# Finer-grained pipelining of the row-length normalisation that produces the fourth gather table, shared between ScalarE and VectorE

A Trainium2 kernel in raw Bass, reviewed for correctness before it was run.

## The reference

~~~python
import numpy as np
import jax
import jax.numpy as jnp
def _softmax(x, axis=-1):
    return jax.nn.softmax(x, axis=axis)
def _gelu(x):
    return jax.nn.gelu(x, approximate=True)
def _silu(x):
    return jax.nn.silu(x)
def _sigmoid(x):
    return jax.nn.sigmoid(x)
def _layernorm(x, axis=-1, eps=1e-05):
    m = jnp.mean(x, axis=axis, keepdims=True)
    v = jnp.var(x, axis=axis, keepdims=True)
    return (x - m) / jnp.sqrt(v + eps)
def _scatter_add(tgt, idx, src, axis=0):
    return tgt.at[idx].add(src)
def _segment_sum(src, seg, n):
    return jax.ops.segment_sum(src, seg, n)
kernel_name = 'mk_gnn_ffn_d2_gnn_r8_1ed52c'
def setup_inputs(seed: int=0):
    np.random.seed(seed)
    _w = jnp.asarray
    def _rec_inputs():
        import jax
        import jax.numpy as jnp
        _gk = jax.random.key(seed)
        x = -0.0003713 + 1 * jax.random.normal(jax.random.fold_in(_gk, 1), (6250, 256), jnp.float32)
        _s = jax.random.randint(jax.random.fold_in(_gk, 2), (50000,), 0, 6250, jnp.int32)
        _d = jax.random.randint(jax.random.fold_in(_gk, 3), (50000,), 0, 6250, jnp.int32)
        _loop = jnp.arange(6250, dtype=jnp.int32)
        src = jnp.concatenate([_s, _d, _loop])
        dst = jnp.concatenate([_d, _s, _loop])
        _o = jnp.argsort(dst, stable=True)
        src = src[_o]
        dst = dst[_o]
        edge_weight = jax.random.uniform(jax.random.fold_in(_gk, 12), (106250,), jnp.float32, 0.0, 0.999998)
        return (x, src, dst, edge_weight)
    x, src, dst, edge_weight = _rec_inputs()
    def _L0_gnn_setup():
        import jax, jax.numpy as jnp
        import numpy as np
        N_NODES = 6250
        N_EDGES = 37500
        D = 256
        EPS = 1e-12
        def _gcn_layer(x, W, b, src, dst, norm, n_nodes):
            xt = x @ W
            msg = xt[src] * norm[:, None]
            agg = jax.ops.segment_sum(msg, dst, num_segments=n_nodes)
            return jax.nn.relu(agg + b)
        key = jax.random.key(seed)
        ks = jax.random.split(key, 10)
        h5_all = jax.random.normal(ks[0], (N_NODES, D), dtype=jnp.float32)
        edge_index = jax.random.randint(ks[1], (2, N_EDGES), 0, N_NODES, dtype=jnp.int64)
        edge_weight = jax.random.uniform(ks[2], (N_EDGES,), dtype=jnp.float32)
        s = 1.0 / np.sqrt(D)
        W6 = jax.random.normal(ks[3], (D, D), dtype=jnp.float32) * s
        b6 = jnp.zeros((D,), dtype=jnp.float32)
        W7 = jax.random.normal(ks[4], (D, D), dtype=jnp.float32) * s
        b7 = jnp.zeros((D,), dtype=jnp.float32)
        Wp = jax.random.normal(ks[5], (D, D), dtype=jnp.float32) * s
        bp = jnp.zeros((D,), dtype=jnp.float32)
        return {'h5_all': h5_all, 'edge_index': edge_index, 'edge_weight': edge_weight, 'W6': W6, 'b6': b6, 'W7': W7, 'b7': b7, 'Wp': Wp, 'bp': bp}
    _L0_gnn_all = _L0_gnn_setup()
    _L0_gnn_in = {k: v for k, v in _L0_gnn_all.items() if k in ('W6', 'b6', 'W7', 'b7', 'Wp', 'bp')}
    del _L0_gnn_all
    def _L0_ffn_setup():
        import math
        import jax, jax.numpy as jnp
        import numpy as np
        CAPACITY_FACTOR = 1.25
        TOP_K = 2
        LN_EPS = 1e-05
        def _layer_norm(x, gamma, beta):
            mu = jnp.mean(x, axis=-1, keepdims=True)
            var = jnp.var(x, axis=-1, keepdims=True)
            return (x - mu) * jax.lax.rsqrt(var + LN_EPS) * gamma + beta
        key = jax.random.key(seed)
        ks = jax.random.split(key, 4)
        B, S, D, F, E = (8, 512, 256, 512, 8)
        x = jax.random.normal(ks[0], (B, S, D), dtype=jnp.float32)
        Wr = jax.random.normal(ks[1], (D, E), dtype=jnp.float32) / np.sqrt(D)
        br = jnp.zeros((E,), jnp.float32)
        W1 = jax.random.normal(ks[2], (E, D, F), dtype=jnp.float32) / np.sqrt(D)
        b1 = jnp.zeros((E, F), jnp.float32)
        W2 = jax.random.normal(ks[3], (E, F, D), dtype=jnp.float32) / np.sqrt(F)
        b2 = jnp.zeros((E, D), jnp.float32)
        gamma = jnp.ones((D,), jnp.float32)
        beta = jnp.zeros((D,), jnp.float32)
        return {'x': x, 'Wr': Wr, 'br': br, 'W1': W1, 'b1': b1, 'W2': W2, 'b2': b2, 'gamma': gamma, 'beta': beta}
    _L0_ffn_all = _L0_ffn_setup()
    _L0_ffn_in = {k: v for k, v in _L0_ffn_all.items() if k in ('Wr', 'br', 'W1', 'b1', 'W2', 'b2', 'gamma', 'beta')}
    del _L0_ffn_all
    def _L1_gnn_setup():
        import jax, jax.numpy as jnp
        import numpy as np
        N = 1250
        E = 37500
        D = 256
        key = jax.random.key(seed)
        k1, k2, k3, k4 = jax.random.split(key, 4)
        x = jax.random.normal(k1, (N, D), dtype=jnp.float32)
        edge_index = jax.random.randint(k2, (2, E), 0, N, dtype=jnp.int32)
        s = 1.0 / np.sqrt(D)
        W1 = jax.random.uniform(k3, (D, D), jnp.float32, -s, s)
        b1 = jnp.zeros((D,), jnp.float32)
        W2 = jax.random.uniform(k4, (D, D), jnp.float32, -s, s)
        b2 = jnp.zeros((D,), jnp.float32)
        return {'x': x, 'W1': W1, 'b1': b1, 'W2': W2, 'b2': b2, 'edge_index': edge_index}
    _L1_gnn_all = _L1_gnn_setup()
    _L1_gnn_in = {k: v for k, v in _L1_gnn_all.items() if k in ('W1', 'b1', 'W2', 'b2')}
    del _L1_gnn_all
    def _L1_ffn_setup():
        import math
        import jax, jax.numpy as jnp
        import numpy as np
        CAPACITY_FACTOR = 1.25
        key = jax.random.key(seed)
        ks = jax.random.split(key, 5)
        B, L, D, F, E = (8, 1024, 256, 1024, 8)
        h = jax.random.normal(ks[0], (B, L, D), dtype=jnp.float32)
        gate_w = jax.random.normal(ks[1], (D, E), dtype=jnp.float32) * 0.02
        gate_b = jnp.zeros((E,), dtype=jnp.float32)
        w1 = jax.random.normal(ks[2], (E, D, F), dtype=jnp.float32) * (1.0 / math.sqrt(D))
        b1 = jnp.zeros((E, F), dtype=jnp.float32)
        w2 = jax.random.normal(ks[3], (E, F, D), dtype=jnp.float32) * (1.0 / math.sqrt(F))
        b2 = jnp.zeros((E, D), dtype=jnp.float32)
        return {'h': h, 'gate_w': gate_w, 'gate_b': gate_b, 'w1': w1, 'b1': b1, 'w2': w2, 'b2': b2}
    _L1_ffn_all = _L1_ffn_setup()
    _L1_ffn_in = {k: v for k, v in _L1_ffn_all.items() if k in ('gate_w', 'gate_b', 'w1', 'b1', 'w2', 'b2')}
    del _L1_ffn_all
    return {'x': x, 'src': src, 'dst': dst, 'edge_weight': edge_weight, 'L0_gnn_W6': _L0_gnn_in['W6'], 'L0_gnn_b6': _L0_gnn_in['b6'], 'L0_gnn_W7': _L0_gnn_in['W7'], 'L0_gnn_b7': _L0_gnn_in['b7'], 'L0_gnn_Wp': _L0_gnn_in['Wp'], 'L0_gnn_bp': _L0_gnn_in['bp'], 'L0_ffn_Wr': _L0_ffn_in['Wr'], 'L0_ffn_br': _L0_ffn_in['br'], 'L0_ffn_W1': _L0_ffn_in['W1'], 'L0_ffn_b1': _L0_ffn_in['b1'], 'L0_ffn_W2': _L0_ffn_in['W2'], 'L0_ffn_b2': _L0_ffn_in['b2'], 'L0_ffn_gamma': _L0_ffn_in['gamma'], 'L0_ffn_beta': _L0_ffn_in['beta'], 'L1_gnn_W1': _L1_gnn_in['W1'], 'L1_gnn_b1': _L1_gnn_in['b1'], 'L1_gnn_W2': _L1_gnn_in['W2'], 'L1_gnn_b2': _L1_gnn_in['b2'], 'L1_ffn_gate_w': _L1_ffn_in['gate_w'], 'L1_ffn_gate_b': _L1_ffn_in['gate_b'], 'L1_ffn_w1': _L1_ffn_in['w1'], 'L1_ffn_b1': _L1_ffn_in['b1'], 'L1_ffn_w2': _L1_ffn_in['w2'], 'L1_ffn_b2': _L1_ffn_in['b2']}
def reference(x, src, dst, edge_weight, L0_gnn_W6, L0_gnn_b6, L0_gnn_W7, L0_gnn_b7, L0_gnn_Wp, L0_gnn_bp, L0_ffn_Wr, L0_ffn_br, L0_ffn_W1, L0_ffn_b1, L0_ffn_W2, L0_ffn_b2, L0_ffn_gamma, L0_ffn_beta, L1_gnn_W1, L1_gnn_b1, L1_gnn_W2, L1_gnn_b2, L1_ffn_gate_w, L1_ffn_gate_b, L1_ffn_w1, L1_ffn_b1, L1_ffn_w2, L1_ffn_b2):
    import jax
    import jax.numpy as jnp
    def _L0_gnn_ref(h5_all, edge_index, edge_weight, W6, b6, W7, b7, Wp, bp):
        import jax, jax.numpy as jnp
        import numpy as np
        N_NODES = 6250
        N_EDGES = 37500
        D = 256
        EPS = 1e-12
        def _gcn_layer(x, W, b, src, dst, norm, n_nodes):
            xt = x @ W
            msg = xt[src] * norm[:, None]
            agg = jax.ops.segment_sum(msg, dst, num_segments=n_nodes)
            return jax.nn.relu(agg + b)
        src, dst = (edge_index[0], edge_index[1])
        deg_out = jax.ops.segment_sum(edge_weight, src, num_segments=N_NODES)
        deg_in = jax.ops.segment_sum(edge_weight, dst, num_segments=N_NODES)
        norm = edge_weight * jax.lax.rsqrt(deg_out[src] * deg_in[dst] + EPS)
        h6 = _gcn_layer(h5_all, W6, b6, src, dst, norm, N_NODES)
        h7 = _gcn_layer(h6, W7, b7, src, dst, norm, N_NODES)
        out = h7 @ Wp + bp
        return out
    def _L0_ffn_ref(x, Wr, br, W1, b1, W2, b2, gamma, beta):
        import math
        import jax, jax.numpy as jnp
        import numpy as np
        CAPACITY_FACTOR = 1.25
        TOP_K = 2
        LN_EPS = 1e-05
        def _layer_norm(x, gamma, beta):
            mu = jnp.mean(x, axis=-1, keepdims=True)
            var = jnp.var(x, axis=-1, keepdims=True)
            return (x - mu) * jax.lax.rsqrt(var + LN_EPS) * gamma + beta
        B, S, D = x.shape
        E = Wr.shape[1]
        N = B * S
        K = TOP_K
        logits = jnp.mean(x, axis=1) @ Wr + br
        routing_weights = jax.nn.softmax(logits, axis=-1)
        capacity = float(math.ceil(N * CAPACITY_FACTOR / E))
        expected_loads = routing_weights.sum(axis=0) * (N / B)
        scale = jnp.where(expected_loads > capacity, capacity / expected_loads, 1.0)
        routing_weights = jax.nn.softmax(routing_weights * scale, axis=-1)
        rw_tok = jnp.broadcast_to(routing_weights[:, None, :], (B, S, E)).reshape(N, E)
        top_w, top_i = jax.lax.top_k(rw_tok, K)
        top_w = jax.nn.softmax(top_w, axis=-1)
        xf = x.reshape(N, D)
        h = jax.nn.gelu(jnp.einsum('nd,edf->enf', xf, W1) + b1[:, None, :], approximate=False)
        y = jnp.einsum('enf,efd->end', h, W2) + b2[:, None, :]
        w_dense = jnp.zeros((N, E), x.dtype).at[jnp.arange(N)[:, None], top_i].add(top_w)
        out = jnp.einsum('ne,end->nd', w_dense, y).reshape(B, S, D)
        out = _layer_norm(out + x, gamma, beta)
        return out
    def _L1_gnn_ref(x, W1, b1, W2, b2, edge_index):
        import jax, jax.numpy as jnp
        import numpy as np
        N = 1250
        E = 37500
        D = 256
        n = x.shape[0]
        loops = jnp.arange(n, dtype=edge_index.dtype)
        src = jnp.concatenate([edge_index[0], loops])
        dst = jnp.concatenate([edge_index[1], loops])
        deg = jax.ops.segment_sum(jnp.ones(src.shape[0], x.dtype), dst, num_segments=n)
        dinv = jnp.where(deg > 0, jax.lax.rsqrt(jnp.maximum(deg, 1e-12)), 0.0)
        norm = dinv[src] * dinv[dst]
        def gcn_conv(h, W, b):
            m = (h @ W)[src] * norm[:, None]
            return jax.ops.segment_sum(m, dst, num_segments=n) + b
        x1 = gcn_conv(x, W1, b1)
        x1 = x1 / jnp.maximum(jnp.linalg.norm(x1, axis=-1, keepdims=True), 1e-12)
        x2 = gcn_conv(x1, W2, b2)
        return x2 + x
    def _L1_ffn_ref(h, gate_w, gate_b, w1, b1, w2, b2):
        import math
        import jax, jax.numpy as jnp
        import numpy as np
        CAPACITY_FACTOR = 1.25
        B, L, D = h.shape
        E = gate_w.shape[1]
        T = B * L
        C = max(1, math.ceil(CAPACITY_FACTOR * T / E))
        x = h.reshape(T, D)
        logits = x @ gate_w + gate_b
        probs = jax.nn.softmax(logits, axis=-1)
        idx = jnp.argmax(probs, axis=-1)
        prb = jnp.take_along_axis(probs, idx[:, None], axis=1)[:, 0]
        one_hot = jax.nn.one_hot(idx, E, dtype=jnp.float32)
        pos = (jnp.cumsum(one_hot, axis=0) * one_hot).sum(-1).astype(jnp.int32) - 1
        kept = pos < C
        pos_safe = jnp.where(kept, pos, C)
        buf = jnp.zeros((E, C, D), dtype=h.dtype).at[idx, pos_safe].set(x, mode='drop')
        hmid = jax.nn.relu(jnp.einsum('ecd,edf->ecf', buf, w1) + b1[:, None, :])
        ybuf = jnp.einsum('ecf,efd->ecd', hmid, w2) + b2[:, None, :]
        pos_g = jnp.minimum(pos, C - 1)
        y_tok = ybuf[idx, pos_g] * (prb * kept)[:, None]
        y = y_tok.reshape(B, L, D)
        y = jnp.nan_to_num(y, nan=0.0, posinf=10000.0, neginf=-10000.0)
        return y
    edge_index = jnp.stack([src, dst])
    x = x + _L0_gnn_ref(_layernorm(x, axis=-1), edge_index, edge_weight, L0_gnn_W6, L0_gnn_b6, L0_gnn_W7, L0_gnn_b7, L0_gnn_Wp, L0_gnn_bp)
    x = x + _L0_ffn_ref(_layernorm(x, axis=-1)[None], L0_ffn_Wr, L0_ffn_br, L0_ffn_W1, L0_ffn_b1, L0_ffn_W2, L0_ffn_b2, L0_ffn_gamma, L0_ffn_beta)[0]
    x = x + _L1_gnn_ref(_layernorm(x, axis=-1), L1_gnn_W1, L1_gnn_b1, L1_gnn_W2, L1_gnn_b2, edge_index)
    x = x + _L1_ffn_ref(_layernorm(x, axis=-1)[None], L1_ffn_gate_w, L1_ffn_gate_b, L1_ffn_w1, L1_ffn_b1, L1_ffn_w2, L1_ffn_b2)[0]
    return x
_drawn_inputs = setup_inputs
def setup_inputs(seed=0):
    import zlib
    import numpy as np
    out = dict(_drawn_inputs(seed))
    spreads = {'L0_gnn_b6': (0.0, 0.1),
     'L0_gnn_b7': (0.0, 0.1),
     'L0_gnn_bp': (0.0, 0.1),
     'L0_ffn_br': (0.0, 0.1),
     'L0_ffn_b1': (0.0, 0.349),
     'L0_ffn_b2': (0.0, 0.1),
     'L0_ffn_gamma': (1.0, 0.2),
     'L0_ffn_beta': (0.0, 0.1),
     'L1_gnn_b1': (0.0, 0.8),
     'L1_gnn_b2': (0.0, 0.1),
     'L1_ffn_gate_b': (0.0, 0.33),
     'L1_ffn_b1': (0.0, 0.8),
     'L1_ffn_b2': (0.0, 0.8)}
    factors = {'L1_gnn_W1': 7.181, 'L1_gnn_W2': 6.131}
    for name, (base, spread) in spreads.items():
        noise = np.random.default_rng([zlib.crc32(name.encode()), seed]).standard_normal(out[name].shape)
        drawn = base * np.exp(spread * noise) if base else spread * noise
        out[name] = jnp.asarray(drawn.astype(out[name].dtype))
    for name, factor in factors.items():
        out[name] = (out[name] * factor).astype(out[name].dtype)
    return out
~~~

## The kernel before

This version passed the check below.

Parts that the change does not touch are left out, as marked.

~~~python
import concourse.bass as bass
from concourse import mybir
from contextlib import ExitStack
N = 6250
D = 256
NE = 106250
P = 128
NT = -(-N // P)
NP = NT * P
LAST = N - (NT - 1) * P
U = 7
RL = 4 * U
GROUPS = ((0, 2), (2, 4), (4, 5), (5, 6), (6, 7))
NI = NT // U
KC = D // P
ROW1 = D + 4
Q = 4
RS_ = 8
PX = (NT - 1) * D // (Q * ROW1)
ROUND = RS_ + PX
PXT = -(-PX * Q * ROW1 // D)
NB = -(-NE // (P * P))
NC = -(-(-(-NE // P)) // 16) * 16
NGR = NC // Q
AHEAD = 4
BEHIND = 5
W = 64
LOW = 64
HIGH = NP // LOW
NPW = NP + W
HB = 8
NBT = NC // HB
PB = 3
FIRST, LAP = 6, 12
assert FIRST + LAP * NI + 4 + U <= NBT
NG = -(-NE // (P * P)) * P // Q
BK = 4
EC = NB * P
# ... lines 39 to 41 left out
CAP = -(-(5 * N) // (4 * E1))
RB = -(-CAP // P)
LASTR = CAP - (RB - 1) * P
HALF = (CAP + 1) // 2
DUMP = E1 * CAP
CLEAR = -(-DUMP // (16 * P))
GT = U * P
DG = D + E1
EPS_LN = 1e-5
EPS_DEG = 1e-12
# ... lines 52 to 69 left out
def gnn_ffn(nc, x, src, dst, edge_weight, W6, b6, W7, b7, Wp, bp, Wr, br, W1a, b1a, W2a, b2a, gamma, beta,
            G1, g1, G2, g2, gate_w, gate_b, w1, b1, w2, b2, out):
    f32, i32, u32, i16, bf16 = (mybir.dt.float32, mybir.dt.int32, mybir.dt.uint32, mybir.dt.int16, mybir.dt.bfloat16)
    ALU, ACT, AX, ENG = mybir.AluOpType, mybir.ActivationFunctionType, mybir.AxisListType, mybir.EngineType
# ... lines 74 to 77 left out
    tab1 = nc.dram_tensor("tab1", [NP, ROW1], f32).ap()
    tab2 = nc.dram_tensor("tab2", [NP, D], f32).ap()
    tab3 = nc.dram_tensor("tab3", [NP, D], f32).ap()
    tab4 = nc.dram_tensor("tab4", [NP, D], f32).ap()
    slots_x = nc.dram_tensor("slots_x", [DUMP + NP, ROW1], f32).ap()
    before_y = nc.dram_tensor("before_y", [NP, D], f32).ap()
    meta_d = nc.dram_tensor("meta_d", [2, EC], f32).ap()
    degrees_d = nc.dram_tensor("degrees_d", [2, NP], f32).ap()
    tab1_v = tab1.rearrange("(h l) d -> l h d", l=LOW)
    ctx = ExitStack()
    with ctx:
        def sb(name, shape, dt=f32):
            return ctx.enter_context(nc.sbuf_tensor(name, shape, dt))
        def sem(name):
            return ctx.enter_context(nc.semaphore(name))
        X = sb("X", [P, NT * D])
        ACC = sb("ACC", [P, (NT + 1) * D])
        WORK = sb("WORK", [P, 14912])
        SRC = sb("SRC", [P, EC], i32)
        DST = sb("DST", [P, EC])
        EW = sb("EW", [P, EC])
        NRM = sb("NRM", [P, EC])
        XIN = sb("XIN", [P, U * D])
        XT = sb("XT", [P, U * D])
        WA = sb("WA", [P, KC * D])
        WBC = sb("WBC", [P, 2 * KC * D])
        BA = sb("BA", [P, D])
        BB = sb("BB", [P, D])
        BC = sb("BC", [P, D])
        GAM = sb("GAM", [P, D])
        BET = sb("BET", [P, D])
        IDN = sb("IDN", [P, P])
        ONE = sb("ONE", [P, P])
        TRI = sb("TRI", [P, P])
        BASE = sb("BASE", [1, NG], i32)
        EXTRA = sb("EXTRA", [1, NG + 1], i32)
        EWX = sb("EWX", [P, 2 * Q])
        SPOT = sb("SPOT", [1, 2 * NG], i32)
        IDX = sb("IDX", [P, Q], i32)
        IOTA = sb("IOTA", [P, P], i16)
        VALID = sb("VALID", [P, NT])
        MV = sb("MV", [P, NT * 2])
        RS = sb("RS", [P, NT])
        SD = sb("SD", [P, NT])
        DINV = sb("DINV", [P, NT])
# ... lines 123 to 126 left out
        SSQ = sb("SSQ", [P, NT])
        NRV = sb("NRV", [P, NT])
        IDS = sb("IDS", [P, NT], i32)
        IDB = sb("IDB", [P, 2 * RB], i32)
        DIE = sb("DIE", [P, 4 * Q])
        DIX = sb("DIX", [P, Q])
        DRX = sb("DRX", [P, Q])
        PRD = sb("PRD", [P, 4 * Q])
        DRT = sb("DRT", [P, 4 * Q])
        DRI = sb("DRI", [P, 4 * Q])
        B7C = sb("B7C", [P, KC])
        RSD = sb("RSD", [P, NT])
        OPR = sb("OPR", [P, NT])
        NMR = sb("NMR", [P, NT])
        EPSL = sb("EPSL", [P, 1])
        EPSD = sb("EPSD", [P, 1])
        ZERO = sb("ZERO", [P, 1])
        SM = sb("SM", [1, 128])
        EXI = sb("EXI", [1, 4], i32)
        WAB = sb("WAB", [P, 2])
        MNT = sb("MNT", [P, KC])
        WRS = sb("WRS", [P, KC * E0])
        GWS = sb("GWS", [P, KC * E1])
        CNT = sb("CNT", [P, NT])
        FILL = sb("FILL", [P, ROW1])
        GBS = sb("GBS", [P, E1])
        GSUM = sb("GSUM", [P, E1])
        B1S = sb("B1S", [P, 2 * FC0])
        B1L = sb("B1L", [P, E1 * FC1])
        PSA = ctx.enter_context(nc.psum_tensor("PSA", [P, 8 * 512], f32))
        PS = [PSA[:, b * 512:(b + 1) * 512] for b in range(8)]
# ... lines 158 to 165 left out
        E_SRC, E_DST = carve(EC).bitcast(i32), carve(EC).bitcast(i32)
        E_W, E_SF, E_DF, T_I = carve(EC), carve(EC), carve(EC), carve(EC).bitcast(i32)
        TEMP = carve(2 * NB)
        S_HI, S_LO = carve(EC), carve(EC)
        LO, HI, LOWW = (carve(2 * HB * width) for width in (LOW, HIGH, LOW))
        STATS = carve(6 * NT)
        assert at[0] <= (NT + 1) * D
        SETS, SET = NGR // RS_, RS_ * Q * W
        SDG = ACC[:, 0:3 * SET]
        ROWS = [WORK[:, j * ROW1:(j + 1) * ROW1] for j in range(RS_ * Q)]
        DEGO = WORK[:, 0:RS_ * Q * ROW1].rearrange("p (j w) -> p j w", w=ROW1)
        ROWS_X = [X[:, j * ROW1:(j + 1) * ROW1] for j in range(PX * Q)]
        DEGO_X = X[:, 0:PX * Q * ROW1].rearrange("p (j w) -> p j w", w=ROW1)
        DIB = WORK[:, RS_ * Q * ROW1:RS_ * Q * ROW1 + NPW]
        DIB_END = DIB[:, NP:NPW]
        DEGROW = DIB[0:2, :]
        assert RS_ * Q * ROW1 + NPW <= 14912
        WB, WC = WBC[:, 0:KC * D], WBC[:, KC * D:2 * KC * D]
        WG = WBC[:, 0:KC * DG]
        REL = WBC[:, 0:EC]
        DOX = NRM[0:LOW, 0:HIGH * 4]
        SEL = [v[:, k * Q * P:(k + 1) * Q * P] for v, n in ((XIN, 3), (XT, 2)) for k in range(n)]
        SELX = XT[:, 2 * Q * P:3 * Q * P]
        DEGS = XT[:, 3 * Q * P:3 * Q * P + Q * W]
        SELD, PLACES = PS[6][:, 0:Q * W], PS[7][:, 0:P]
        NS = len(SEL)
        assert NS > AHEAD
        META = WORK[:, 3 * U * D:3 * U * D + 2 * EC]
        EWO = XT
        GMIN, GMAX = XIN[:, 0:NG], XIN[:, NG:2 * NG]
        EXF = XIN[0:1, 2 * NG:3 * NG + 1]
        SPT = XIN[0:1, 2 * EC - NG:2 * EC].bitcast(i32)
        INT, PART = XIN[:, 0:EC].bitcast(i32), XT[:, 0:EC]
        TT = WORK[:, 0:2 * U * D]
        TU = WORK[:, 2 * U * D:3 * U * D]
        H7T = [WORK[:, 5376 + k * KC * GT:5376 + (k + 1) * KC * GT] for k in range(2)]
        HID = [XIN, XT]
        RUN, RSM = [XIN[:, k * D:(k + 1) * D] for k in range(2)], XIN[:, 2 * D:2 * D + NT]
        RSL, NEG = XIN[:, 3 * D:3 * D + 1], XIN[:, 3 * D + 1:3 * D + 2]
        SFT = [WORK[:, 8960 + k * KC * GT:8960 + (k + 1) * KC * GT] for k in range(2)]
        FT = [WORK[:, 8960 + k * D:8960 + (k + 1) * D] for k in range(BK)]
        XG = [WORK[:, RS_ * Q * ROW1 + k * D:RS_ * Q * ROW1 + (k + 1) * D] for k in range(2)]
# ... lines 208 to 214 left out
        YS = WORK[:, 9780:9780 + 2 * RB * D]
        W1L = ACC[:, 0:2 * KC * F1]
        W2L = ACC[:, 4096:4096 + 2 * FC1 * D]
        RBF = ACC[:, 8192:8192 + 2 * RB * ROW1]
        B2L = [GAM, BET]
        YV, YC, YE = ([XT[:, (3 * k + n) * D:(3 * k + n + 1) * D] for k in range(2)] for n in range(3))
        YM = XT[:, 6 * D:7 * D].bitcast(i32)
        WGT = MV[:, 0:2 * RB]
        NX = NT * E1
        G0 = 8960 + BK * D
        LG, TA, PA, E8, E8I = (WORK[:, G0 + k * NX:G0 + (k + 1) * NX] for k in range(5))
        MX, SE, PRB, IXF, POS, KEP, SLT, DMP, NIDI, NID, DMN = (
            WORK[:, G0 + 5 * NX + k * 64:G0 + 5 * NX + k * 64 + NT] for k in range(11))
        NY = E1 * (NT + len(GROUPS))
        GY = G0 + 5 * NX + 11 * 64
        OH, CU, CUM = (WORK[:, GY + k * NY:GY + (k + 1) * NY] for k in range(3))
        RESET = [WORK[:, GY + 3 * NY + k * 128:GY + 3 * NY + (k + 1) * 128] for k in range(2)]
        assert GY + 3 * NY + 256 <= 14912
        RING = [WORK[:, u * ROW1:(u + 1) * ROW1] for u in range(RL)]
        RINGS = WORK[:, 0:RL * ROW1].rearrange("p (u d) -> p u d", d=ROW1)
# ... lines 235 to 297 left out
        NU = 2 * FC0 * 2
        NU1 = FC1 * 2
        PARTS = ((0, RB - 1, P), (RB - 1, RB, LASTR))
        def in_x(layer, g):
            return layer == 0 and g < 2 * ROUND and g % ROUND >= RS_
        def turn_of(layer, g):
            n = NGR * layer + g
# ... lines 305 to 326 left out
        def stage(t):
            s = t % (2 * U)
            return TT[:, s * D:(s + 1) * D]
        def sums(t):
            return ACC[:, t * D:(t + 1) * D]
        def turned(n):
# ... lines 333 to 359 left out
        def _(sp):
# ... lines 361 to 377 left out
            def store_table(k, tab):
                for i in range(NI):
                    b = i % 2
                    for u in range(U):
                        t = U * i + u
                        sp.wait_ge(s_put, NT * k + t + 1)
                        sp.dma_start(tab[t * P:(t + 1) * P, 0:D], sums(t) if k >= TAB3 else stage(t)).then_inc(s_st[b], 16)
                    if i:
                        sp.wait_ge(s_st[1 - b], 16 * U * ((4, 3)[1 - b] * k + (i - 1) // 2 + 1))
# ... lines 387 to 448 left out
            store_table(TAB3, tab3)
            store_table(TAB4, tab4)
            def load_expert(e):
                k = e % 2
# ... lines 453 to 481 left out
        def _(po):
# ... lines 483 to 495 left out
            def gather_edges(layer, tab, width):
                for g in range(NGR):
                    m = turn_of(layer, g)
                    if layer == 0 and g == ROUND:
                        po.wait_ge(s_din, 1)
                        po.memset(SDG, 0.0).then_inc(s_sz, 1)
# ... lines 502 to 561 left out
            gather_wide(tab3, D)
            table_stored(TAB4)
            po.iota(NIDI.bitcast(i32), pattern=[[P, NT]], base=0, channel_multiplier=1).then_inc(s_nid, 1)
            po.iota(E8I.bitcast(i32), pattern=[[0, NT], [1, E1]], base=0, channel_multiplier=0).then_inc(s_nid, 1)
# ... lines 566 to 599 left out
        def _(pe):
# ... lines 601 to 610 left out
            for b in range(NBT):
# ... lines 612 to 614 left out
                for j in range(HB):
                    k = b % 2 * HB + j
                    last = pe.matmul(hsrc, LOWW[:, k * LOW:(k + 1) * LOW], HI[:, k * HIGH:(k + 1) * HIGH],
                                     start=(b == 0 and j == 0), stop=(b == NBT - 1 and j == HB - 1))
                last.then_inc(s_hp, 1)
            def degree_sums(into, weights, chosen):
# ... lines 621 to 625 left out
            for g in range(NGR):
                k, n = divmod(g, RS_)
                if not n and k >= 4:
                    pe.wait_ge(s_da, RS_ * (k - 3))
                if not n % 2:
                    pe.wait_ge(s_sd, g // 2 + 1)
                last = degree_sums(PS[1 + k % 4][0:2, n * W:(n + 1) * W], EWO[:, 2 * Q * g:2 * Q * (g + 1)],
# ... lines 633 to 674 left out
            def gate_step(g):
                n, turn = divmod(g, 3)
                if turn == 1 and n < NT + KC:
                    turn_node(n)
                if turn == 2 and 2 <= n < NT + KC + 3:
                    gate_node(n - 2)
            def sum_edges(layer):
# ... lines 682 to 704 left out
            def turn_sums(t, n):
                if t >= turned(n):
                    pe.wait_ge(s_ft, NT * n + t - turned(n) + 1)
                for c in range(KC):
                    last = pe.transpose(slot_f(t, n)[:, c * P:(c + 1) * P], sums(t)[:, c * P:(c + 1) * P], IDN[:, :])
                last.then_inc(s_tt, 1)
            def tile_products(w, used, taken, n):
# ... lines 712 to 772 left out
            def turn_rows(i):
                for u in range(U):
# ... lines 775 to 778 left out
                    for c in range(KC):
                        last = pe.transpose(slot_t(t)[:, c * P:(c + 1) * P],
                                            HID[i % 2][:, u * D + c * P:u * D + (c + 1) * P], IDN[:, :])
                    last.then_inc(s_xtp, 1)
            def up_products(i):
# ... lines 784 to 808 left out
            for i in range(NI):
                if i:
                    turn_rows(i)
                up_products(i)
                if not i:
                    pe.wait_ge(s_fws, 1)
                down_products(i)
            pe.wait_ge(s_od, NT)
            sum_edges(2)
            pe.wait_ge(s_w2, 64)
            tile_products(WA, s_u5, s_a5, 2)
            pe.wait_ge(s_a5, NT)
            sum_edges(3)
            def positions(j):
# ... lines 823 to 884 left out
        def _(ac):
# ... lines 886 to 891 left out
            def deviation_of_batch(i, n):
                ac.wait_ge(s_vb, NI * n + i + 1)
                ac.activation(SD[:, U * i:U * (i + 1)].rearrange("p (t a) -> p t a", a=1),
                              MV[:, 2 * U * i:2 * U * (i + 1)].rearrange("p (t c) -> p t c", c=2)[:, :, 1:2],
                              ACT.Sqrt, bias=EPSL[:, :]).then_inc(s_sb, 1)
            def normalise_first(t):
                if t >= 2 * U and t % U == 0:
                    ac.wait_ge(s_stg, t - U)
                ac.activation(stage(t), X[:, t * D:(t + 1) * D], ACT.Identity, bias=NMR[:, t:t + 1],
                              scale=RS[:, t:t + 1]).then_inc(s_put, 1)
            for b in range(NBT):
                ac.wait_ge(s_hs, b + 1)
                if b >= 2:
                    ac.wait_ge(s_hp, b - 1)
                for j in range(HB - PB):
                    k, c = b % 2 * HB + j, HB * b + j
                    last = ac.activation(LOWW[:, k * LOW:(k + 1) * LOW], LO[:, k * LOW:(k + 1) * LOW], ACT.Copy,
                                         scale=EW[:, c:c + 1])
                last.then_inc(s_hw, 1)
                i, step = divmod(b - FIRST - LAP, LAP)
                if step == 0 and 0 <= i < NI:
                    deviation_of_batch(i, 0)
                i, step = divmod(b - FIRST - LAP - 4, LAP)
                if 0 <= i < NI and step < U:
                    if not step:
                        ac.wait_ge(s_nmx, i + 1)
                    normalise_first(U * i + step)
            ac.wait_ge(s_metad, 32)
            ac.wait_ge(s_hp, NBT)
            ac.activation(ACC[:, 3 * SET:(NT + 1) * D], ZERO[:, :].to_broadcast([P, (NT + 1) * D - 3 * SET]), ACT.Copy)\
                .then_inc(s_sz, 1)
            def roots(g):
                h = slice(Q * (g % 4), Q * (g % 4 + 1))
                ac.wait_ge(s_prd, g + 1)
                ac.activation(DRT[:, h], PRD[:, h], ACT.Sqrt, bias=EPSD[:, :]).then_inc(s_dr, 1)
            def scale_selection(g):
                ac.wait_ge(s_nm, g + 1)
                for j in range(Q):
                    part = SEL[g % NS][:, j * P:(j + 1) * P]
                    last = ac.activation(part, part, ACT.Copy, scale=NRM[:, Q * g + j:Q * g + j + 1])
                last.then_inc(s_scl, 1)
            def copy_turned(into, t, n):
                ac.wait_ge(s_tt, NT * n + t + 1)
                ac.activation(into, by_block(slot_f(t, n)), ACT.Copy).then_inc(s_ft, 1)
            for g in range(3):
                roots(g)
# ... lines 938 to 946 left out
            with ac.If(window_count(ENG.Activation, NG) > 0):
                with ac.Fori(0, NGR) as g:
                    with ac.If(window_count(ENG.Activation, g) > 0):
                        ac.wait_ge(s_rp, ac.snap(turn))
                        ac.activation(DRT[:, 0:Q], PRD[:, 0:Q], ACT.Sqrt, bias=EPSD[:, :]).then_inc(s_rs, 1)
                        ac.reg_add(turn, turn, 1)
                    ac.nop()
                ac.nop()
            ac.wait_ge(s_cnt, 1)
            ac.activation(DINV[:, :], CNT[:, :], ACT.Sqrt).then_inc(s_root, 1)
            for m in range(NT + BK - 1):
                if m < NT:
# ... lines 959 to 966 left out
                if i >= 2:
                    ac.wait_ge(s_stg, NT * TAB2 + U * (i - 1))
                ac.activation(stage(t), TU[:, t % U * D:(t % U + 1) * D], ACT.Relu).then_inc(s_put, 1)
            ac.wait_ge(s_par, 144)
            def copy_batch(i):
# ... lines 972 to 977 left out
            for n in range(4 * NI):
# ... lines 979 to 982 left out
                ac.activation(H7T[i % 2][:, fo * GT + hf * (GT // 2):fo * GT + (hf + 1) * (GT // 2)],
                              PS[n % 3][:, 0:GT // 2], ACT.Relu, bias=B7C[:, fo:fo + 1]).then_inc(s_h7, 1)
                if n % 4 == 3 and i >= 2:
                    deviation_of_batch(i - 2, 1)
                if n % 4 == 3 and 1 <= i < NI - 1:
                    copy_batch(i + 1)
            for i in range(NI - 2, NI):
# ... lines 990 to 992 left out
            ac.wait_ge(s_e1, 2)
            ac.activation(SM[0:1, 48:56], SM[0:1, 40:48], ACT.Exp, bias=SM[0:1, 3:4]).then_inc(s_x1, 1)
            ac.wait_ge(s_e1, 3)
            ac.activation(SM[0:1, 113:114], SM[0:1, 112:113], ACT.Exp).then_inc(s_x1, 1)
            def copy_rows(i):
                for u in range(U):
                    t = U * i + u
                    ac.wait_ge(s_xtp, t + 1)
                    ac.activation(by_block(XT0)[:, :, u * P:(u + 1) * P], by_block(slot_t(t)), ACT.Copy)\
                        .then_inc(s_xt, 1)
            def gelus(i):
                for q in range(NU):
                    fe, hf = q // 2, q % 2
                    ac.wait_ge(s_up, NU * i + q + 1)
                    ac.activation(H0[:, fe * GT + hf * (GT // 2):fe * GT + (hf + 1) * (GT // 2)],
                                  PS[q % 4][:, 0:GT // 2], ACT.Gelu, bias=B1S[:, fe:fe + 1]).then_inc(s_hid, 1)
            def deviation_of_tiles(n, u0, u1):
                ac.wait_ge(s_v7, n)
                ac.activation(NR7[:, u0:u1].rearrange("p (u a) -> p u a", a=1),
                              MV7[:, 2 * u0:2 * u1].rearrange("p (u c) -> p u c", c=2)[:, :, 1:2],
                              ACT.Sqrt, bias=EPSL[:, :]).then_inc(s_d7, 1)
            copy_rows(0)
            ac.wait_ge(s_fw, 64)
            gelus(0)
            for i in range(1, NI):
                copy_rows(i)
                deviation_of_tiles(i, 0, U)
                gelus(i)
                deviation_of_batch(i - 1, 2)
            deviation_of_tiles(NI, 0, BK)
            deviation_of_tiles(NI + 1, BK, U)
            deviation_of_batch(NI - 1, 2)
            for t in range(NT):
                ac.wait_ge(s_xn, t + 1)
                x_t = X[:, t * D:(t + 1) * D]
                ac.activation(x_t, x_t, ACT.Identity, bias=NMR[:, t:t + 1]).then_inc(s_xb, 1)
            def lengths(i):
                for u in range(U):
                    t = U * i + u
                    ac.wait_ge(s_a5, t + 1)
                    last = ac.activation(TU[:, u * D:(u + 1) * D], HID[i % 2][:, u * D:(u + 1) * D], ACT.Square,
                                         accum_out=SSQ[:, t:t + 1])
                last.then_inc(s_sq, 1)
                ac.wait_ge(s_sq, i + 1)
                ac.activation(NRV[:, U * i:U * (i + 1)], SSQ[:, U * i:U * (i + 1)], ACT.Sqrt).then_inc(s_nr, 1)
            def stage_scaled(i):
                ac.wait_ge(s_nrv, i + 1)
                for u in range(U):
                    t = U * i + u
                    ac.activation(sums(t), HID[i % 2][:, u * D:(u + 1) * D], ACT.Copy, scale=NRV[:, t:t + 1])\
                        .then_inc(s_put, 1)
            lengths(0)
            for i in range(NI):
                if i + 1 < NI:
                    lengths(i + 1)
                stage_scaled(i)
            def copy_last(t):
                if t >= BK:
                    ac.wait_ge(s_u6, t - BK + 1)
                copy_turned(by_block(FT[t % BK]), t, 3)
            def normalise(i):
                deviation_of_batch(i, 3)
                ac.wait_ge(s_n6, i + 1)
                if U * i >= RL:
                    ac.wait_ge(s_sct[U * i % RL // U], 16 * U * (U * i // RL))
                for u in range(U):
                    t = U * i + u
                    ac.activation(RING[t % RL][:, 0:D], X[:, t * D:(t + 1) * D], ACT.Identity, bias=NMR[:, t:t + 1],
                                  scale=RS[:, t:t + 1]).then_inc(s_nrm, 1)
            def exponents(j):
                a, b = U * GROUPS[j][0] * E1, U * GROUPS[j][1] * E1
                ac.wait_ge(s_ei, j + 1)
                ac.activation(TA[:, a:b], TA[:, a:b], ACT.Exp).then_inc(s_eo, 1)
            for n in range(NT + KC):
                ac.wait_ge(s_lt, n + 1)
                if n >= 2:
                    ac.wait_ge(s_gate, n - 1)
                ac.activation(XG[n % 2], slot_n(n), ACT.Copy).then_inc(s_lc, 1)
            ac.wait_ge(s_gate, NT + KC + 1)
            ac.activation(LG, PS[6][:, 0:NX], ACT.Copy).then_inc(s_lc, 1)
            for c in range(KC):
                ac.activation(WG[:, c * DG + D:(c + 1) * DG], slot_g(NT + c), ACT.Copy).then_inc(s_lc, 1)
            ac.activation(GSUM[:, :], slot_g(NT + KC), ACT.Copy).then_inc(s_lc, 1)
            for t in range(BK - 1):
                copy_last(t)
            for t in range(NT):
                if t + BK - 1 < NT:
                    copy_last(t + BK - 1)
                for j, (i0, i1) in enumerate(GROUPS):
                    if t == U * i1 + 2:
                        exponents(j)
                if t % U == U - 1:
                    normalise(t // U)
            exponents(len(GROUPS) - 1)
            for e in range(E1):
                for r in range(RB):
                    ac.wait_ge(s_1t, RB * e + r + 1)
                    if e and r == 0:
                        ac.wait_ge(s_1u, NU1 * e)
                    rows = min(P, CAP - r * P)
                    ac.activation(by_block(XT1)[:, :, r * P:r * P + rows],
                                  by_block(PS[r % BK][:, 0:D])[:, :, 0:rows], ACT.Copy)\
                        .then_inc(s_1x, 1)
                if e:
# ... lines 1097 to 1106 left out
        def _(ve):
# ... lines 1108 to 1112 left out
            step = dve.tell
            def slot(v, u):
                return v[:, u * D:(u + 1) * D]
            def moments(i):
# ... lines 1117 to 1179 left out
            for b in range(NBT):
# ... lines 1181 to 1192 left out
                if b in statistics:
                    statistics_of(statistics[b])
                i, turn = divmod(b - FIRST - LAP - 2, LAP)
                if turn == 0 and 0 <= i < NI:
                    scales_of_batch(i)
            ve.wait_ge(s_hp, NBT)
# ... lines 1199 to 1288 left out
            def wide_groups(layer):
                with ve.If(window_count(ENG.DVE, NG) > 0):
                    with ve.Fori(0, NGR) as g:
                        extra = window_count(ENG.DVE, g)
                        with ve.If(extra > 0):
                            base = a_node(first_node(g))
                            chained(ve.tensor_copy(IDX[:, :], edges(SRC, g)))
                            ve.sem_inc(s_ri, 1)
                            if not layer:
                                wide_norms(g, base, extra)
                            chained(ve.tensor_copy(DRX[:, :], edges(DST, g)))
# ... lines 1300 to 1351 left out
            def sum_weighted():
# ... lines 1353 to 1370 left out
                for g in range(NGR):
# ... lines 1372 to 1384 left out
                    if n < NGR:
                        step(degrees_of(DEGS, SELD, window_of(n)))
                        step(place(SEL[n % NS], edges(DST, n)))
                    if not g:
                        ve.wait_ge(s_sz, 2)
                    ve.wait_ge(s_p, g + 1)
# ... lines 1391 to 1421 left out
            def degree_selection(b):
                return ve.tensor_tensor(
                    SDG[:, b % 12 * HB * W:(b % 12 + 1) * HB * W].rearrange("p (j n) -> p j n", n=W),
                    PLACES[:, 0:W].rearrange("p (a n) -> p a n", a=1).to_broadcast([P, HB, W]),
                    by_edge(REL[:, HB * b:HB * (b + 1)]).to_broadcast([P, HB, W]), ALU.is_equal)
            def add_degrees(sums, first):
                nodes = DEGROW[:, bass.ds(first, W)]
                return ve.tensor_tensor(nodes, nodes, sums, ALU.add)
            def wide_degrees():
                with ve.If(window_count(ENG.DVE, NG) > 0):
# ... lines 1432 to 1449 left out
            for g in range(NGR):
                k, n = divmod(g, RS_)
                load_window(g)
                if not n:
                    ve.wait_ge(s_dp, g + RS_)
                if g:
                    ve.wait_ge(s_da, g)
                add_degrees(PS[1 + k % 4][0:2, n * W:(n + 1) * W], window_of(g)).then_inc(s_da, 1)
                if n % 2 and g // 2 + RS_ < NGR // 2:
                    degree_selection(g // 2 + RS_).then_inc(s_sd, 1)
            ve.wait_ge(s_da, NGR)
# ... lines 1461 to 1489 left out
            for t in range(NT):
                ve.wait_ge(s_u2, t + 1)
                if t >= U:
                    ve.wait_ge(s_put, NT * TAB2 + t - U + 1)
                ve.tensor_tensor(TU[:, t % U * D:(t % U + 1) * D], slot_p(t), BA[:, :], ALU.add).then_inc(s_a2, 1)
            def add_bias(t):
                if t < NT:
# ... lines 1497 to 1509 left out
            def add_to_mean(t):
                scale = RSL if t == NT - 1 else RS[:, t:t + 1]
                if t >= 2:
                    ve.wait_ge(s_dv, summed[t - 2])
                run = RUN[t % 2]
                step(ve.scalar_tensor_tensor(run, X[:, t * D:(t + 1) * D], scale, run, ALU.mult, ALU.add))
                summed.append(dve.now())
            def row_stats(t):
# ... lines 1518 to 1524 left out
            for t in range(NT):
                i, u = divmod(t, U)
                ve.wait_ge(s_d3, t + 1)
                x_t = X[:, t * D:(t + 1) * D]
# ... lines 1529 to 1534 left out
                if u == U - 1:
# ... lines 1536 to 1539 left out
                    row_moments(t).then_inc(s_vb, 1)
                if i and not u:
                    scales_of_rows(i - 1)
                if i:
# ... lines 1544 to 1597 left out
            def feed(i):
                for u in range(U):
                    t = U * i + u
                    ve.tensor_scalar(slot(HID[i % 2], u), X[:, t * D:(t + 1) * D], MV[:, 2 * t:2 * t + 1],
                                     RS[:, t:t + 1], ALU.subtract, ALU.mult).then_inc(s_xin, 1)
            feed(0)
# ... lines 1604 to 1622 left out
            def add_biases(i):
                ve.wait_ge(s_xtp, U * (i + 1))
                y, x7 = (v.rearrange("p (u d) -> p u d", d=D) for v in (HID[i % 2][:, :], X[:, U * i * D:U * (i + 1) * D]))
                for v, other in ((y, BC), (x7, BET)):
                    step(ve.tensor_tensor(v, v, other[:, :].rearrange("p (a d) -> p a d", a=1)
                                          .to_broadcast([P, U, D]), ALU.add))
                settle()
            def take(i, u0, u1):
                for u in range(u0, u1):
                    t = U * i + u
                    y = slot(HID[i % 2], u)
                    ve.wait_ge(s_mm, t + 1)
                    ve.tensor_tensor(y, slot_o(t), y, ALU.add).then_inc(s_od, 1)
# ... lines 1636 to 1640 left out
            def finish(i, n, u0, u1):
                ve.wait_ge(s_d7, n)
                step(ve.reciprocal(R7[:, u0:u1], NR7[:, u0:u1]))
                for u in range(u0, u1):
                    y = slot(HID[i % 2], u)
                    last = ve.scalar_tensor_tensor(y, y, MV7[:, 2 * u:2 * u + 1], GAM[:, :], ALU.subtract, ALU.mult)
                step(last)
                settle()
                for u in range(u0, u1):
                    x_t = X[:, (U * i + u) * D:(U * i + u + 1) * D]
                    last = ve.scalar_tensor_tensor(x_t, slot(HID[i % 2], u), R7[:, u:u + 1], x_t, ALU.mult, ALU.add)
                step(last)
                settle()
# ... lines 1654 to 1662 left out
            def stage_third(i):
# ... lines 1664 to 1668 left out
                settle()
                for t in range(U * i, U * (i + 1)):
                    ve.tensor_scalar(sums(t), X[:, t * D:(t + 1) * D], MV[:, 2 * t:2 * t + 1], RSD[:, t:t + 1],
                                     ALU.subtract, ALU.mult).then_inc(s_put, 1)
            add_biases(0)
            for i in range(NI - 1):
                feed(i + 1)
                if i:
                    stage_third(i - 1)
                take(i, 0, U)
                finish(i, i + 1, 0, U).then_inc(s_vb, 1)
                add_biases(i + 1)
            stage_third(NI - 2)
            take(NI - 1, 0, BK)
            step(finish(NI - 1, NI, 0, BK))
            take(NI - 1, BK, U)
            finish(NI - 1, NI + 1, BK, U).then_inc(s_vb, 1)
            stage_third(NI - 1)
            ve.wait_ge(s_w2, 64)
            step(ve.tensor_scalar(OPR[:, :], RS[:, :], 1.0, None, ALU.add))
            step(ve.scalar_tensor_tensor(NMR[:, :].rearrange("p (t a) -> p t a", a=1), means, -1.0,
                                         RS[:, :].rearrange("p (t a) -> p t a", a=1), ALU.mult, ALU.mult))
            settle()
            def begin_node(t):
                if t < NT:
                    x_t = X[:, t * D:(t + 1) * D]
                    ve.scalar_tensor_tensor(x_t, x_t, OPR[:, t:t + 1], BB[:, :], ALU.mult, ALU.add).then_inc(s_xn, 1)
            ve.wait_ge(s_put, NT * (TAB3 + 1))
            sum_edges(2, begin_node)
            def copy_turned(t):
                ve.wait_ge(s_tt, 2 * NT + t + 1)
                if t >= BK:
                    ve.wait_ge(s_u5, t - BK + 1)
                ve.tensor_copy(FT[t % BK], slot_f(t, 2)).then_inc(s_ft, 1)
            def hidden(t):
                i, u = t // U, t % U
                if i >= 2 and not u:
                    ve.wait_ge(s_put, NT * TAB4 + U * (i - 1))
                ve.wait_ge(s_u5, t + 1)
                ve.scalar_tensor_tensor(slot(HID[i % 2], u), slot_p(t), DINV[:, t:t + 1], BA[:, :],
                                        ALU.mult, ALU.add).then_inc(s_a5, 1)
            def length_scales(i):
                ve.wait_ge(s_nr, i + 1)
                nr = NRV[:, U * i:U * (i + 1)]
                step(ve.tensor_scalar(nr, nr, 1e-12, None, ALU.max))
                settle()
                step(ve.reciprocal(nr, nr))
                settle()
                ve.tensor_tensor(nr, nr, DINV[:, U * i:U * (i + 1)], ALU.mult).then_inc(s_nrv, 1)
            for m in range(NT + BK - 1):
                if m < NT:
                    copy_turned(m)
                t = m - BK + 1
                if t >= 0:
                    hidden(t)
                    if t % U == U - 1 and t > U:
                        length_scales(t // U - 1)
            length_scales(NI - 1)
            ve.wait_ge(s_put, NT * (TAB4 + 1))
            def prepare_gating(g):
                if g != RS_:
                    return
                ve.wait_ge(s_nid, 2)
                step(ve.tensor_copy(NID, NIDI.bitcast(i32)))
                step(ve.tensor_copy(E8, E8I.bitcast(i32)))
                ve.memset(ends_of(OH, 0, 0), 0.0)
                for reset in RESET:
                    step(ve.memset(reset, 1.0))
                settle()
                for k in range(2):
                    ends = RESET[k][:, 0:E1 * (U * (k + 1) + 1)].rearrange("p (e s) -> p s e", e=E1)[:, 0:1, :]
                    step(ve.memset(ends, 0.0))
                settle()
                step(ve.tensor_scalar(PA, E8, -1.0, float(E1), ALU.mult, ALU.add))
                step(ve.tensor_scalar(DMP, NID, float(DUMP), None, ALU.add))
                step(ve.tensor_scalar(DMN, NID, float(DUMP + 1), None, ALU.add))
                settle()
            sum_edges(3, prepare_gating)
            ve.wait_ge(s_xb, NT)
            def by_tile(v, t0, t1):
                return v[:, t0 * E1:t1 * E1].rearrange("p (t e) -> p t e", e=E1)
            def spread(v, t0, t1):
                return v[:, t0:t1].rearrange("p (t a) -> p t a", a=1).to_broadcast([P, t1 - t0, E1])
            def choose(j):
                t0, t1 = (U * i for i in GROUPS[j])
                ve.wait_ge(s_n6, GROUPS[j][1])
                lg, ta, oh = by_tile(LG, t0, t1), by_tile(TA, t0, t1), chosen_of(OH, j)
                sums_8, bias_8 = (v[:, :].rearrange("p (a e) -> p a e", a=1).to_broadcast([P, t1 - t0, E1])
                                  for v in (GSUM, GBS))
                step(ve.tensor_tensor(ta, spread(NMR, t0, t1), sums_8, ALU.mult))
                step(ve.tensor_tensor(lg, lg, spread(RS, t0, t1), ALU.mult))
                settle()
                step(ve.tensor_tensor(ta, ta, bias_8, ALU.add))
                settle()
                step(ve.tensor_tensor(lg, lg, ta, ALU.add))
# ... lines 1764 to 1827 left out
            for t in range(NT):
                i, u = divmod(t, U)
                ve.wait_ge(s_u6, t + 1)
                if not t:
                    ve.wait_ge(s_lc, NT + KC + 4)
                x_t, lg_t = X[:, t * D:(t + 1) * D], LG[:, t * E1:(t + 1) * E1]
                step(ve.scalar_tensor_tensor(lg_t, slot_6(t)[:, D:DG], DINV[:, t:t + 1], lg_t, ALU.mult, ALU.add))
                ve.scalar_tensor_tensor(x_t, slot_6(t)[:, 0:D], DINV[:, t:t + 1], x_t, ALU.mult, ALU.add)\
                    .then_inc(s_a6, 1)
                if u == 0 and i:
                    scales(i - 1)
                if u:
# ... lines 1840 to 1891 left out
_INS = ['x', 'src', 'dst', 'edge_weight', 'L0_gnn_W6', 'L0_gnn_b6', 'L0_gnn_W7', 'L0_gnn_b7', 'L0_gnn_Wp', 'L0_gnn_bp',
# ... lines 1893 to 1895 left out
def kernel(**inputs):
# ... lines 1897 to 1902 left out
    for name in _INS:
        a = _np.ascontiguousarray(inputs[name])
        arrays[f"in_{name}"] = a
        args.append(nc.dram_tensor(f"in_{name}", a.shape, _mybir.dt.from_np(a.dtype), kind="ExternalInput").ap())
    args.append(nc.dram_tensor("out_x", (N, D), _mybir.dt.float32, kind="ExternalOutput").ap())
# ... lines 1908 to 1911 left out
~~~

## The change

The change turns the batch-of-seven length and scale work before `tab4` into a per-tile pipeline. ScalarE squares tile t as soon as VectorE delivers it and stages tile t-9 in the same step, so tables are stored earlier and `HID` slots free up one at a time. VectorE computes the reciprocal lengths two tiles into the next batch. It also takes the last three staged tiles from ScalarE, which shortens the tail before the last edge sum.

~~~diff
--- before.py
+++ after.py
@@ -1025,28 +1025,28 @@
             for t in range(NT):
                 ac.wait_ge(s_xn, t + 1)
                 x_t = X[:, t * D:(t + 1) * D]
                 ac.activation(x_t, x_t, ACT.Identity, bias=NMR[:, t:t + 1]).then_inc(s_xb, 1)
-            def lengths(i):
-                for u in range(U):
-                    t = U * i + u
-                    ac.wait_ge(s_a5, t + 1)
-                    last = ac.activation(TU[:, u * D:(u + 1) * D], HID[i % 2][:, u * D:(u + 1) * D], ACT.Square,
-                                         accum_out=SSQ[:, t:t + 1])
-                last.then_inc(s_sq, 1)
-                ac.wait_ge(s_sq, i + 1)
-                ac.activation(NRV[:, U * i:U * (i + 1)], SSQ[:, U * i:U * (i + 1)], ACT.Sqrt).then_inc(s_nr, 1)
-            def stage_scaled(i):
-                ac.wait_ge(s_nrv, i + 1)
-                for u in range(U):
-                    t = U * i + u
-                    ac.activation(sums(t), HID[i % 2][:, u * D:(u + 1) * D], ACT.Copy, scale=NRV[:, t:t + 1])\
-                        .then_inc(s_put, 1)
-            lengths(0)
-            for i in range(NI):
-                if i + 1 < NI:
-                    lengths(i + 1)
-                stage_scaled(i)
+            def square(t):
+                i, u = divmod(t, U)
+                ac.wait_ge(s_a5, t + 1)
+                ac.activation(TU[:, u * D:(u + 1) * D], HID[i % 2][:, u * D:(u + 1) * D], ACT.Square,
+                              accum_out=SSQ[:, t:t + 1]).then_inc(s_sq, 1)
+                if u == U - 1:
+                    ac.wait_ge(s_sq, t + 1)
+                    ac.activation(NRV[:, U * i:U * (i + 1)], SSQ[:, U * i:U * (i + 1)], ACT.Sqrt).then_inc(s_nr, 1)
+            def stage_scaled(t):
+                i, u = divmod(t, U)
+                if not u:
+                    ac.wait_ge(s_nrv, i + 1)
+                ac.activation(sums(t), HID[i % 2][:, u * D:(u + 1) * D], ACT.Copy, scale=NRV[:, t:t + 1])\
+                    .then_inc(s_put, 1)
+            for t in range(NT):
+                square(t)
+                if t >= U + 2:
+                    stage_scaled(t - U - 2)
+            for t in range(NT - U - 2, NT - 3):
+                stage_scaled(t)
             def copy_last(t):
                 if t >= BK:
                     ac.wait_ge(s_u6, t - BK + 1)
                 copy_turned(by_block(FT[t % BK]), t, 3)
@@ -1701,10 +1701,10 @@
                     ve.wait_ge(s_u5, t - BK + 1)
                 ve.tensor_copy(FT[t % BK], slot_f(t, 2)).then_inc(s_ft, 1)
             def hidden(t):
                 i, u = t // U, t % U
-                if i >= 2 and not u:
-                    ve.wait_ge(s_put, NT * TAB4 + U * (i - 1))
+                if i >= 2:
+                    ve.wait_ge(s_put, NT * TAB4 + t - 2 * U + 1)
                 ve.wait_ge(s_u5, t + 1)
                 ve.scalar_tensor_tensor(slot(HID[i % 2], u), slot_p(t), DINV[:, t:t + 1], BA[:, :],
                                         ALU.mult, ALU.add).then_inc(s_a5, 1)
             def length_scales(i):
@@ -1720,11 +1720,15 @@
                     copy_turned(m)
                 t = m - BK + 1
                 if t >= 0:
                     hidden(t)
-                    if t % U == U - 1 and t > U:
+                    if t % U == 1 and t > U:
                         length_scales(t // U - 1)
             length_scales(NI - 1)
+            ve.wait_ge(s_nrv, NI)
+            for t in range(NT - 3, NT):
+                ve.tensor_scalar(sums(t), slot(HID[t // U % 2], t % U), NRV[:, t:t + 1], None, ALU.mult)\
+                    .then_inc(s_put, 1)
             ve.wait_ge(s_put, NT * (TAB4 + 1))
             def prepare_gating(g):
                 if g != RS_:
                     return
~~~

## The check

The check is the build for the chip, then a run in the instruction-level simulator with its race detector on. The run must end, and the outputs must be finite and agree with the reference within bounds. The ways it can end:

A. it passes
B. a data race: two accesses to the same memory (SBUF, PSUM or DRAM) that nothing orders, a PSUM bank conflict among them
C. a semaphore race: a wait that different increments can meet, or an increment or clear that is not ordered with a wait and can change what the wait sees
D. deadlock or hang: instructions wait on each other for ever, whether the build finds the cycle, the simulator stops, or the run times out
E. NaN or inf turns up in an output or on the way
F. wrong values: finite, but they differ from the reference by more than the check allows
G. a read of memory that was never written or still holds another tile's data, or an access out of bounds
H. the build refuses the kernel: no space, an operand or instruction that the hardware rules do not allow, or a check of the builder such as low-precision accumulation
I. the chip stops the program with an error

## The review, before the run

The constants are NT = 49, U = 7 and NI = 7. Semaphore values below are relative to `NT * TAB4`.

**`s_put`, the place that deserves the least trust.** Before the change, ScalarE alone raised it 49 times in tile order. So `sp.wait_ge(s_put, NT * k + t + 1)` in `store_table` meant that tile t was written. Now ScalarE raises it for tiles 0..45 and VectorE for tiles 46..48. The total is still 46 + 3 = 49, but the order of the two sets matters.

VectorE starts its three after `length_scales(NI - 1)` and `ve.wait_ge(s_nrv, NI)`. That rests on `s_nr` >= 7, which ScalarE raises after `square(48)`. By then ScalarE has issued only `stage_scaled(0..38)`. Still ahead are `stage_scaled(39)` in the same trip and 40..45 in the tail loop.

Nothing makes VectorE wait for these seven. Its last wait on `s_put` before its own increments is in `hidden(48)`, at 48 - 14 + 1 = 35. `stage_scaled(42)` waits for the same `s_nrv` >= 7, so tiles 42..45 are released together with VectorE's tiles.

Take the sync engine's wait for tile 42, value 43. It can be met by 43 ScalarE increments, or by 40 of them plus VectorE's three. In the second case the DMA reads `sums(42)` before or while ScalarE writes it. The same ambiguity holds for waits at 40 to 48.

The overlap is not remote. After `s_nr`, VectorE runs three 7-column operations and then its tiles. By the cost table under the Trainium skill's "VectorE: DVE Perf Modes", a 256-element ScalarE SBUF pass is (224 + 256)/1.2 = 400 ns. Tiles 39..45 therefore take about 2.8 µs. A VectorE pass is at most (58 + 256)/0.96, about 330 ns. All three VectorE increments can land before ScalarE finishes.

The sync engine does not lag enough to hide this. After batch 5 it waits only for the stores of batch 4. A wait for `s_put` >= `NT * TAB4 + NT - 3` before the VectorE loop would have ordered the two sets, and it is absent.

**Which report comes first.** The ambiguous wait comes before the bad DMA read. A semaphore report is the natural first one; an SBUF race on `ACC` is its consequence.

**Checked and safe:**
- `HID` reuse: `hidden(t)` waits for `t - 2 * U + 1`, so `stage_scaled(t - 14)` is done, and `square(t - 14)` precedes it on ScalarE. These values stop at 35, below any VectorE increment.
- Later use of `XIN`/`XT` as selections follows `ve.wait_ge(s_put, NT * (TAB4 + 1))`. That full total needs both engines, so it is sound.
- `s_sq` now rises 49 times; `ac.wait_ge(s_sq, t + 1)` at u = 6 covers all seven `SSQ` columns. It also separates reuse of `TU`.
- `s_nr` and `s_nrv` rise 7 times each. `length_scales(0..5)` run at t = 8, 15, 22, 29, 36, 43 and number 6 runs after the loop.
- No deadlock: `stage_scaled(7i)` follows `square(7i + 9)`, while its scale is released after `hidden(7i + 8)`. `hidden(t)` needs `stage_scaled(t - 14)`, which follows `square(t - 5)`.
- Coverage: the main loop stages 0..39, the ScalarE tail 40..45, VectorE 46..48. No tile is missed or doubled.
- `sums(t)` overwrite: `hidden` waits on `s_u5`, so TensorE's transposes of those sums are finished, on either engine's path.
- `NRV` read by VectorE: guarded by `s_nrv` >= 7.
- Shapes and dtypes: fp32 [128, 256] SBUF operands and a [128, 1] scalar, the form used elsewhere. The multiply equals the old `Copy` with scale, so the numerics hold.

Chances: A 6%, B 20%, C 68%, D 1%, E 1%, F 2%, G 1%, H 1%, I 0%.

Forecast: C.

## The result

The version failed with a semaphore race.

~~~text
SemaphoreRace: DVE (I-50076) increments semaphore 148:tile_staged from 189 to 190 and is not ordered after SP (I-567)'s wait for it >= 187, which can be met by Activation (I-27520) (incremented it to 187) and also by this update: on hardware the wait may pass after either.
~~~

## The repair

A later version passed the same check. Against the failing version:

~~~diff
--- before.py
+++ after.py
@@ -1038,19 +1038,19 @@
                 i, u = divmod(t, U)
                 if not u:
                     ac.wait_ge(s_nrv, i + 1)
                 ac.activation(sums(t), HID[i % 2][:, u * D:(u + 1) * D], ACT.Copy, scale=NRV[:, t:t + 1])\
                     .then_inc(s_put, 1)
             for t in range(NT):
                 square(t)
                 if t >= U + 2:
                     stage_scaled(t - U - 2)
-            for t in range(NT - U - 2, NT - 3):
+            for t in range(NT - U - 2, NT):
                 stage_scaled(t)
             def copy_last(t):
                 if t >= BK:
                     ac.wait_ge(s_u6, t - BK + 1)
                 copy_turned(by_block(FT[t % BK]), t, 3)
             def normalise(i):
                 deviation_of_batch(i, 3)
                 ac.wait_ge(s_n6, i + 1)
                 if U * i >= RL:
@@ -1718,22 +1718,18 @@
             for m in range(NT + BK - 1):
                 if m < NT:
                     copy_turned(m)
                 t = m - BK + 1
                 if t >= 0:
                     hidden(t)
                     if t % U == 1 and t > U:
                         length_scales(t // U - 1)
             length_scales(NI - 1)
-            ve.wait_ge(s_nrv, NI)
-            for t in range(NT - 3, NT):
-                ve.tensor_scalar(sums(t), slot(HID[t // U % 2], t % U), NRV[:, t:t + 1], None, ALU.mult)\
-                    .then_inc(s_put, 1)
             ve.wait_ge(s_put, NT * (TAB4 + 1))
             def prepare_gating(g):
                 if g != RS_:
                     return
                 ve.wait_ge(s_nid, 2)
                 step(ve.tensor_copy(NID, NIDI.bitcast(i32)))
                 step(ve.tensor_copy(E8, E8I.bitcast(i32)))
                 ve.memset(ends_of(OH, 0, 0), 0.0)
                 for reset in RESET:
~~~

## Which parts matter

Each of these was run through the same check:

- only the part of the repair at lines 1047 to 1047 (from `for t in range(NT - U - 2, NT - 3):`) of the failing version: failed with a semaphore race, as before
- only the part of the repair at lines 1727 to 1730 (from `ve.wait_ge(s_nrv, NI)`) of the failing version: deadlocked ("DeadlockException: Deadlock detected! / simulate(): machine quiescent with 10 timeline(s) still parked — deadlock: /   core 0 I-21013: parked on SemWait { wait: SyncWait { sync_type: semaphore, id: 153, ant_name: Some("rows_gathered_2"), wait_mode: sem_ge_imm, wait_value: Some(4864), wait_reg: None }, receive_overhead_ns: 12 }")

## Why

**The fault.** The change gave `s_put` a second producer in the same counting range. The failing version keeps `sp.wait_ge(s_put, NT * k + t + 1)` in `store_table`, which treats the count as a tile number. That holds only while tile t is always the increment numbered t + 1.

ScalarE now stages tiles 0..45. VectorE stages 46..48 in `for t in range(NT - 3, NT):`. Between `length_scales(NI - 1)` and that loop VectorE's one wait is `ve.wait_ge(s_nrv, NI)`. Nothing there waits for ScalarE's remaining tiles.

**The numbers.** The value of `TAB4` is not printed. The tool's values fit only 3, since `NT * TAB4` is then 147 and 187..190 fall inside 148..196. Relative to 147, the wait for 187 is number 40, the store of tile 39.

ScalarE calls `stage_scaled(38)` in trip t = 47. In trip 48 it runs `square(48)`, raises `s_nr` for the last batch, and only then calls `stage_scaled(39)`. VectorE's `length_scales(NI - 1)` needs that `s_nr`, so 39 ScalarE increments are certain before VectorE adds its first. 39 + 1 = 40, so 187 is the lowest wait that a VectorE increment can meet, and it is the one the tool names. Waits 187..195 are all ambiguous. The wait for 196 needs all 49 increments.

**What the message shows besides.** In the simulated run Activation took the count to 187, and DVE took it from 189 to 190. At relative count 43 with at least one increment from DVE, ScalarE had signalled at most 42 tiles, 0..41. The value that releases the store of tile 42 was therefore reached before tile 42 was signalled. This holds whichever of VectorE's three increments it was, which the message does not say. Whether the sync engine stood at that wait at that moment is not shown.

**The repair.** It has two lines of action, and both are needed.
- `for t in range(NT - U - 2, NT):` gives tiles 46..48 back to ScalarE.
- The deletion of VectorE's loop removes the second producer. The deleted `ve.wait_ge(s_nrv, NI)` guarded only that loop's reads of `NRV`.

The runs of parts decide this. With the first alone, VectorE still increments, 49 + 3 = 52 in all, and the semaphore race remains. With the second alone, only 46 increments happen, so the count stops at 193.

Nobody shown raises it further. In code order ScalarE's tail loop ends after tile 45. The sync engine's later waits for 194..196, and VectorE's `ve.wait_ge(s_put, NT * (TAB4 + 1))` before `sum_edges(3, prepare_gating)`, then cannot be met. The parked timeline that is printed waits on `rows_gathered_2`. Its engine is not named, and reading it as downstream of the missing stores is an inference.

Together the two parts cure the fault. One in-order engine raises `s_put` in tile order again, so value t + 1 again means that tile t is written. The check is not merely silenced.

**Not involved.** The per-tile `square`, the wait in `hidden` with `t - 2 * U + 1`, and the move of `length_scales` to `t % U == 1` all stay in the passing version.

**Not settled.** Keeping the split and adding `ve.wait_ge(s_put, NT * TAB4 + NT - 3)` before VectorE's loop would put its increments after ScalarE's 46. By the arithmetic that removes the ambiguity; not run. Whether an SBUF race on `ACC` would also have been reported is not shown.

## On a chip

The fault can do harm on a chip: the sync engine can store `sums(t)` to `tab4` before ScalarE has written it, and the last edge sum would then gather rows of stale or half-written data. This rests on the code and on the tool's own words that "on hardware the wait may pass after either"; no run on a chip is shown, so how often it would happen is unknown.

## The review in hindsight

The review was right in both cause and letter. The deciding step was to list which `stage_scaled` calls stand before the `s_nr` that releases VectorE: "By then ScalarE has issued only `stage_scaled(0..38)`." From this it found that waits at 40 to 48 could be met by either engine, and the tool's 187 is the first of them.

It did not stop at the total of 46 + 3 = 49, which is correct and hides the fault. It worked the example at tile 42, and the 190 in the tool's message is the value of that very wait. It also placed the semaphore report ahead of the SBUF race on `ACC`, and a semaphore report is the one that came; no report on `ACC` is shown. Its remedy, a wait for `NT * TAB4 + NT - 3`, is not the repair that was made and has not been run.

## What to carry to other kernels

When part of a loop moves to another engine, look for every wait that reads the loop's semaphore as an item number. A correct total is not enough: where the second engine takes the last items and shares the semaphore, as here, its first increment must be ordered after all of the first engine's, or the count no longer says which item is ready. Where that order is missing, find the lowest wait at risk by adding one to the number of increments that certainly precede the new producer's first. When such a split is undone, restore the old producer's range and remove the new one together; each half alone failed here, one with the same race and one with a deadlock.
